# A change to a kernel

A Trainium2 kernel in raw Bass. Each change is traced through the code before it is run; then its result is given, and at the end why.

## The inputs

From the reference program:

~~~python
kernel_name = 'mk_gnn_resnorm_d4_gnn_r32_0b03c5'
~~~

The reference program's inputs, by name, type and shape:

~~~text
x: float32 [3125, 16]
src: int32 [100000]
dst: int32 [100000]
edge_attr_16: float32 [100000, 16]
edge_attr_2: float32 [100000, 2]
edge_attr_3: float32 [100000, 3]
edge_attr_48: float32 [100000, 48]
L1_gnn_fc0_w1: float32 [48, 48]
L1_gnn_fc0_b1: float32 [48]
L1_gnn_fc0_w2: float32 [48, 320]
L1_gnn_fc0_b2: float32 [320]
L1_gnn_fc1_w1: float32 [48, 48]
L1_gnn_fc1_b1: float32 [48]
L1_gnn_fc1_w2: float32 [48, 320]
L1_gnn_fc1_b2: float32 [320]
L1_gnn_bn0_gs: float32 [16]
L1_gnn_bn0_bs: float32 [16]
L1_gnn_bn0_gv: float32 [4]
L1_gnn_bn1_gs: float32 [16]
L1_gnn_bn1_bs: float32 [16]
L2_gnn_W_enet: float32 [2, 256]
L2_gnn_b_enet: float32 [256]
L2_gnn_W_root: float32 [16, 16]
L2_gnn_bias: float32 [16]
L2_gnn_gamma: float32 [16]
L2_gnn_beta: float32 [16]
L3_gnn_W1: float32 [16, 16]
L3_gnn_b1: float32 [16]
L3_gnn_W2: float32 [16, 16]
L3_gnn_b2: float32 [16]
~~~

## The kernel

This version passes the check below. Parts that the changes do not touch are left out, as marked.

~~~python
from contextlib import ExitStack
import concourse.bass as bass
from concourse import mybir
ALU = mybir.AluOpType
ACT = mybir.ActivationFunctionType
AX = mybir.AxisListType
F32 = mybir.dt.float32
BF16 = mybir.dt.bfloat16
F16 = mybir.dt.float16
I32 = mybir.dt.int32
F32R = mybir.dt.float32r
RMAX = bass.bass_isa.ReduceOp.max
P = 128
N = 3125
E = 100000
D = 16
NB = -(-N // P)
NP_ = NB * P
T = 8
SUP = T * P
NSUP = 98
EP = NSUP * SUP
PAIRS = NSUP // 2
EK = 48
NV = 4
MJ = D + NV
MF = D + 3 * NV
EPS = 1e-5
DUMP = NP_ - 1
NC = 5
NH = NB // NC
CW = NC * P
AT = 7
WPAIR = [[6, 6], [2, 6]]
EH = 64
GP = 3
OA = 5
PT = T - GP
MID = NP_ // 2
R = 4
ROUNDS = NSUP // R
MP = [2 * (MF + 1), 2 * D]
QUADS = PAIRS // 2
GW = NH * 3 * D
AW = NH * D
ABANK = 512 // AW
EW = 6 * D
EBANK = 512 // EW
BIAS = NB - 1
assert PAIRS % 2 == 1 and NSUP % 2 == 0 and NSUP % R == 2 and EP >= E and NP_ > N
def repeat(ap, axis, n):
    wide = ap.unsqueeze(axis)
    shape = list(wide.shape)
    shape[axis] = n
    return wide.broadcast_to(shape)
def build(nc, a):
    with ExitStack() as ctx:
        def sb(name, shape, dt=F32):
            return ctx.enter_context(nc.sbuf_tensor(name, shape, dt))
        def sem(name):
            return ctx.enter_context(nc.semaphore(name))
        with nc.sbuf_tensor("big", [P, 2, T, NH * MP[0]], F32R) as big, nc.sbuf_tensor("oh5", [P, 2, T, CW], F32R) as oh5:
            pass
        oht = sb("oht", [P, 2, NC, SUP], BF16)
        mk = sb("mk", [P, 2, T, GW], BF16)
        mkf = mk[:, :, :, :].rearrange("p b t n -> p b (t n)").bitcast(F32)[:, :, 0:T * AW]\
            .rearrange("p b (t n) -> p b t n", t=T)
        rest = sb("rest", [P, 2 * T * (NH * MP[0] + CW) - NC * SUP - T * GW])
        iota_h = rest[:, 0:NP_ // 2].bitcast(F16)
        REST0 = NP_ // 2 + R * SUP // 2
        VW = R * 2 * T * (3 * D + 2) // 2
# ... lines 72 to 83 left out
        src_h = sb("src_h", [P, NSUP, T])
# ... lines 85 to 93 left out
        iota_f = sb("iota_f", [P, NP_])
# ... lines 95 to 115 left out
        oh_h = sb("oh_h", [P, 2, T, NH])
# ... lines 117 to 121 left out
        vb = eat[:, :, 0:SUP // 2].bitcast(F16)
        pid_c = sb("pid_c", [P, NC])
# ... lines 124 to 164 left out
        ps = ctx.enter_context(nc.psum_tensor("ps", [P, 8, 512], F32))
        psf = ps[:, :, :].rearrange("p b n -> p (b n)")
        TBANK = [0, 1, 2, 3, 4, 6, 7]
# ... lines 168 to 214 left out
        g_in = {p: [sem(f"g_in{p}_{b}") for b in range(2 if p < 3 else R)] for p in (2, 3, 4)}
# ... lines 216 to 220 left out
        gm_done = {p: sem(f"gm_done{p}") for p in (2, 3, 4)}
        mk_done = {p: sem(f"mk_done{p}") for p in (2, 3, 4)}
# ... lines 223 to 241 left out
        tabs = [nc.dram_tensor(f"table{p}", (NP_, w), F32, kind="Internal").ap()
                for p, w in enumerate([D, MF, D, 3 * D // 2, 3 * D // 2])]
        tabw = [D, MF, D, 3 * D // 2, 3 * D // 2]
        vtab = nc.dram_tensor("vtab", (NSUP, SUP), F16, kind="Internal").ap()
# ... lines 246 to 256 left out
        def load_window(eng, s, table=None):
            word = eng.value_load((win if table is None else table)[0:1, bass.ds(s, 1)], min_val=0, max_val=(1 << 23) - 1)
            lo = eng.snap(word & 31, min_val=0, max_val=NB - 1)
            hi = eng.snap((word >> 5) & 31, min_val=1, max_val=NB)
            off = eng.snap(word >> 10, min_val=0, max_val=4096)
            return lo, hi, off
        @block.sync
        def _(sp):
# ... lines 265 to 279 left out
            for i, n in enumerate(["gs0", "bs0", "gv0", "gs1", "bs1", "bias", "gamma", "beta", "gb1"]):
                k = a[n].shape[0]
                sp.dma_start(par[:, i, 0:k], a[n].rearrange("(o k) -> o k", o=1).broadcast_to([P, k])).then_inc(s_par, 16)
            sp.dma_start(c2[:, :], a["gb2"].rearrange("(o k) -> o k", o=1).broadcast_to([P, D])).then_inc(s_par, 16)
            def store_table(p):
                sp.wait_ge(s_tabr, p + 1)
                rows = tab[:, :, 0:tabw[p]] if p < 3 else tabbf
                sp.dma_start(tabs[p].rearrange("(q p) f -> p q f", p=P), rows).then_inc(s_tab, 16)
            def load_idx(p, b, s):
                sp.dma_start(idx[:, b, :], gidxv[p][bass.ds(s, 1), :, :].rearrange("o p t -> p (o t)")).then_inc(idx_in[p][b], 16)
            def load_eat(l, b, s):
                sp.dma_start(eat[0:2 * EK, b, 0:SUP // 2], a["eat"][bass.ds(s, 1), :, :].rearrange("o k n -> k (o n)")).then_inc(eat_in[l][b], 16)
            for p in range(2):
                for b in range(2):
# ... lines 294 to 301 left out
                if p == 1:
                    sp.wait_ge(s_rowv, 1)
                    sp.dma_start(vtab, row_v).then_inc(s_vtab, 16)
                with sp.Fori(1, PAIRS) as i:
                    for b in range(2):
# ... lines 307 to 311 left out
            def load_vb(p, k, s):
                sp.dma_start(vb[:, k, :], vtab[bass.ds(s, 1), :].broadcast_to([P, SUP])).then_inc(vb_in[p][k], 16)
            def refill(p, i, k):
                sp.wait_ge(g_in[p][k], i * 16 * T)
                load_idx(p, k, i * 4 + 2 * k)
                sp.wait_ge(oht_done[p], (i * 2 + k - 1) * NC)
                load_vb(p, k, i * 4 + 2 * k + 1)
            sp.wait_ge(h_mm[1], NSUP)
            for k in range(2):
                load_vb(2, k, 2 * k + 1)
                for h in range(2):
                    sp.wait_ge(gl_in[1][k][h], PAIRS * 16 * (T // 2))
                load_idx(2, k, 2 * k)
            store_table(2)
            with sp.Fori(1, QUADS) as i:
                for k in range(2):
                    refill(2, i, k)
            refill(2, QUADS, 0)
            def load_tail(p, b, s):
                sp.dma_start(vb[:, b, 0:PT * P], vtab[bass.ds(s, 1), GP * P:SUP].broadcast_to([P, PT * P]))\
                    .then_inc(vb_in[p][b], 16)
            for p in (3, 4):
                sp.wait_ge(oht_done[p - 1], (PAIRS if p == 3 else NSUP) * NC)
                for b in range(2):
                    load_tail(p, b, b)
                for r in range(R):
                    if p == 3 and r < 2:
                        sp.wait_ge(g_in[2][r], (QUADS + 1 - r) * 16 * T)
                    elif p == 4:
                        sp.wait_ge(g_in[3][r], (ROUNDS + (1 if r < 2 else 0)) * 16 * GP)
                    load_idx(p, r, r)
                store_table(p)
                def refill_ring(i, r, more):
                    s = i * R + r
                    if more:
                        sp.wait_ge(g_in[p][r], (i + 1) * 16 * GP)
                        load_idx(p, r, s + R)
                    sp.wait_ge(oht_done[p], s * NC + NC)
                    load_tail(p, r % 2, s + 2)
                with sp.Fori(0, ROUNDS - 1) as i:
                    for r in range(R):
                        refill_ring(i, r, True)
                for r in range(R):
                    refill_ring(ROUNDS - 1, r, r < 2)
            sp.wait_ge(s_fin, 1)
            full = N // P
            sp.dma_start(a["out"][0:full * P, :].rearrange("(q p) f -> p q f", p=P), x[:, 0:full, :]).then_inc(s_out, 16)
            sp.dma_start(a["out"][full * P:N, :], x[0:N - full * P, full, :]).then_inc(s_out, 16)
            sp.wait_ge(s_out, 32)
            sp.wait_ge(s_tab, 16 * 5)
        @block.gpsimd
        def _(pool):
            nc.gpsimd.iota(iota_i[:, :], [[1, NP_]], base=0, channel_multiplier=0).then_inc(s_iota, 1)
            nc.gpsimd.iota(pid_i[:, :], [[0, 1]], base=0, channel_multiplier=1).then_inc(s_iota, 1)
# ... lines 366 to 369 left out
            def rest_of(j, r):
                pool.wait_ge(ea_hi, j + 1)
                nc.gpsimd.tensor_tensor(ea16[:, r, :, :, :], ea16[:, r, :, :, :], vals[:, r, :, :, 0:D],
                                        ALU.subtract).then_inc(ea_rest, 1)
            def low_part(j, r):
                pool.wait_ge(ea_mid, j + 1)
                nc.gpsimd.tensor_tensor(vals[:, r, :, :, 2 * D + 1:3 * D + 1], ea16[:, r, :, :, :],
                                        vals[:, r, :, :, D + 1:2 * D + 1], ALU.subtract).then_inc(ea_lo, 1)
            rest_of(0, 0)
            with pool.Fori(0, PAIRS // R) as i:
                for r in range(R):
                    rest_of(i * R + (r + 1), (r + 1) % R)
                    low_part(i * R + r, r)
            low_part(PAIRS - 1, 0)
            def gather(p, b, seen):
                pool.sem_inc(s_step, 1)
                pool.wait_ge(idx_in[p][b], seen * 16)
                pool.sem_inc(s_step, 1)
                for t in range(T if p == 2 else GP):
                    nc.gpsimd.indirect_dma_start(
                        out=(gb if p == 2 else gr)[:, b, t, 0:tabw[p]], out_offset=None, in_=tabs[p],
                        in_offset=bass.IndirectOffsetOnAxis(ap=idx[:, b, t:t + 1], axis=0)).then_inc(g_in[p][b], 16)
            def gather_half(p, b, seen, h):
                pool.sem_inc(s_step, 1)
                if h == 0:
                    pool.wait_ge(idx_in[p][b], seen * 16)
                    pool.sem_inc(s_step, 1)
                for t in range(h * (T // 2), (h + 1) * (T // 2)):
                    nc.gpsimd.indirect_dma_start(
                        out=gb[:, b, t, 0:tabw[p]], out_offset=None, in_=tabs[p],
                        in_offset=bass.IndirectOffsetOnAxis(ap=idx[:, b, t:t + 1], axis=0)).then_inc(gl_in[p][b][h], 16)
            for p in range(2):
                pool.wait_ge(s_tab, 16 * (p + 1))
                for b in range(2):
                    for h in range(2):
                        gather_half(p, b, 1, h)
                with pool.Fori(1, PAIRS) as i:
# ... lines 407 to 410 left out
            def gather_pair(i, k):
                pool.wait_ge(vp_done, (i * 2 + k) * 6 + 1)
                gather(2, k, i + 1)
# ... lines 414 to 420 left out
                def gather_ring(i, r):
                    pool.wait_ge(sc_done[p], i * R + r + 1)
                    gather(p, r, i + 1)
# ... lines 424 to 429 left out
        def _(act):
            taken = [0]
            def root(out, in_):
                act.wait_ge(s_sqi, taken[0] + 1)
                nc.scalar.activation(out, in_, ACT.Sqrt).then_inc(s_sqo, 1)
                taken[0] += 1
            def node_root():
                root(r1_root[:, :], r1[:, :])
            def stat_root():
                root(sv_root[:, :], sv[:, 0:D])
            def load_pair(i, r):
                act.wait_ge(ea_lo, i * R + r + 1)
                act.sem_inc(s_turn, 1)
                for b in range(2):
                    nc.scalar.dma_start(ea16[:, r, b, :, :].rearrange("p t f -> p (t f)"),
                                        e16[bass.ds(i * 2 * R + 2 * r + b, 1), :, :].rearrange("o p f -> p (o f)")).then_inc(ea_in[r], 16)
            def high_part(j, r, seen):
                act.wait_ge(ea_in[r], seen * 32)
                act.wait_ge(row_used[0], j + 1)
                nc.scalar.activation(vals[:, r, :, :, 0:D], ea16[:, r, :, :, :], ACT.Copy).then_inc(ea_hi, 1)
            def mid_part(j, r):
                act.wait_ge(ea_rest, j + 1)
                nc.scalar.activation(vals[:, r, :, :, D + 1:2 * D + 1], ea16[:, r, :, :, :], ACT.Copy).then_inc(ea_mid, 1)
# ... lines 453 to 475 left out
            for l in range(2):
                def hidden(s, b):
                    act.wait_ge(h_mm[l], s + 1)
                    nc.scalar.activation(ht[0:EH + EK + 1, b, 0:SUP // 2], ps[0:EH + EK + 1, 5, :], ACT.Relu,
                                         bias=b1[l][0:EH + EK + 1, 0:1]).then_inc(h_act[l], 1)
                def source_onehots(s, b, h):
                    t0, t1 = 4 * h, min(4 * h + 4, AT)
                    for t in range(t0, t1):
                        nc.scalar.activation(oh5[:, b, t, :], iota_f[:, 0:CW], ACT.Abs,
                                             bias=src_n[:, bass.ds(s, 1), t]).then_inc(a_abs[l], 1)
                    act.wait_ge(a_abs[l], s * AT + t1)
                    nc.scalar.activation(oh5[:, b, t0:t1, :], oh5[:, b, t0:t1, :].bitcast(F32),
                                         ACT.Relu, bias=ones[:, 0:1], scale=-1.0).then_inc(a_done[l], 1)
                def step(s, b, first, last):
                    if not first:
                        act.wait_ge(sc_mm[l], s * T - 4)
                    source_onehots(s, b, 0)
                    if not last:
                        if not (first and b == 0):
                            act.wait_ge(w_mm[l], s * 4)
                        hidden(s + 1, 1 - b)
                    if not first:
                        act.wait_ge(sc_mm[l], s * T)
                    source_onehots(s, b, 1)
# ... lines 500 to 523 left out
            for p in (3, 4):
                def window_onehots(i, r):
                    s = i * R + r
                    lo, hi, off = load_window(act, s)
                    with act.Fori(lo, hi) as c:
                        c = nc.s_assert_within(c, 0, NB - 1, skip_runtime_bounds_check_because="a block index out of the window table")
                        turn = act.snap((off + c) & (R - 1), min_val=0, max_val=R - 1)
                        act.wait_ge(of_used[p], off + c + 1)
                        act.sem_inc(s_turn, 1)
                        for t in range(OA):
                            oh = oh_f[:, bass.ds(turn, 1), t, :].rearrange("p o n -> p (o n)")
                            nc.scalar.activation(oh, iota_h[:, bass.ds(c * P, P)], ACT.Abs,
                                                 bias=dst_f[:, bass.ds(s, 1), t], scale=-1.0).then_inc(of_abs[p], 1)
                        act.wait_ge(of_abs[p], (off + c) * OA + OA)
                        act.sem_inc(s_turn, 1)
                        oh = oh_f[:, bass.ds(turn, 1), 0:OA, :].rearrange("p o t n -> p (o t n)")
                        nc.scalar.activation(oh, oh, ACT.Relu, bias=ones[:, 0:1], scale=-1.0).then_inc(of_ready[p], 1)
# ... lines 541 to 553 left out
        def _(pe):
            def zero_bank(bk):
                return nc.tensor.matmul(ps[:, bk, :], zeros[:, 0:P], zeros[:, :], start=True, stop=False, skip_group_check=True)
            def pair_windows(w, j, rhs_of, out_of):
                lo, hi, off = load_window(pe, j, win2)
                with pe.Fori(lo, hi) as c:
                    c = nc.s_assert_within(c, 0, NB - 1, skip_runtime_bounds_check_because="a block index out of the window table")
                    out = out_of(c)
                    for h in range(2):
                        pe.wait_ge(oh_ready[w][h], off + c + 1)
                        for t in range(T):
                            mm = nc.tensor.matmul(out, oh_r[:, h, t, :], rhs_of(h, t),
                                                  start=False, stop=False, skip_group_check=True)
                        mm.then_inc(oh_used[w][h], 1)
            def partition_sum(k):
                pe.wait_ge(s_str, k + 1)
                nc.tensor.matmul(ps[:, 5, 0:32], ones[:, :], stat[:, :], start=True, stop=True,
                                 skip_group_check=True).then_inc(s_sts, 1)
            def node_product(k, rows, n, wts):
                F = P // n
# ... lines 574 to 576 left out
                def group_products(j):
                    pe.wait_ge(s_nmc, nm_banks[k] + j + 1)
                    for u in range(4 * j, min(4 * j + 4, groups)):
                        m = min(n, NB - u * n)
                        mm = nc.tensor.matmul(ps[:, 5, 64 + u * n * D:64 + (u * n + m) * D], xt[0:m * F, u, :],
                                              wts[0:m * F, 0:m * D], start=True, stop=True, skip_group_check=True)
                    return mm
# ... lines 584 to 601 left out
            def mean_step(j, r):
                lo, hi, off = load_window(pe, j, win2)
                pe.wait_ge(ea_lo, j + (R + 1))
                with pe.Fori(lo, hi) as c:
                    c = nc.s_assert_within(c, 0, NB - 1, skip_runtime_bounds_check_because="a block index out of the window table")
                    at = pe.snap(c * 64, min_val=0, max_val=(NB - 1) * 64)
                    for h in range(2):
                        pe.wait_ge(oh_ready[0][h], off + c + 1)
                        for t in range(T):
                            mm = nc.tensor.matmul(psf[:, bass.ds(at, 3 * D + 1)], oh_p[:, h, :, t],
                                                  vals[:, r, h, t, 0:3 * D + 1], start=False, stop=False, skip_group_check=True)
                        mm.then_inc(oh_used[0][h], 1)
                nc.tensor.matmul(ps[:, 6, 0:32], zeros[:, 0:P], zeros[:, 0:32], start=True, stop=True)\
                    .then_inc(row_used[0], 1)
# ... lines 616 to 618 left out
            mean_step(PAIRS - 1, 0)
            nc.tensor.matmul(ps[:, 6, 0:32], zeros[:, 0:P], zeros[:, 0:32], start=True, stop=True).then_inc(s_accd, 1)
            pe.wait_ge(s_par, 16 * 21)
            for l in range(2):
                W = NH * MP[l]
# ... lines 624 to 630 left out
                def scatter_tile(s, b, t):
                    if t % 4 == 0:
                        pe.wait_ge(o_done[l], s * 2 + (t // 4 + 1))
                        pe.wait_ge(a_done[l], s * 2 + (t // 4 + 1))
                    if t == AT:
                        pe.wait_ge(l_done[l], s * 2 + 2)
                    for c in range(NC):
                        out = ps[:, c, 0:W] if l == 0 else ps[:, c // 3, (c % 3) * W:(c % 3 + 1) * W]
                        mm = nc.tensor.matmul(out, oh5[:, b, t, c * P:(c + 1) * P], big[:, b, t, 0:W],
                                              start=False, stop=False, skip_group_check=True)
                    mm.then_inc(sc_mm[l], 1)
                def hidden(s, b, n):
                    pe.wait_ge(eat_in[l][b], n * 16)
                    nc.tensor.matmul(ps[:, 5, :], w1[l][:, :], eat[:, b, 0:SUP // 2],
                                     start=True, stop=True).then_inc(h_mm[l], 1)
                def weights(s, b, t, first):
                    if t == 0:
                        pe.wait_ge(h_act[l], s + 1)
                    back = 1 if l == 0 else 2
                    if t % 2 == 0 and not (first and b == 0 and t // 2 < back):
                        pe.wait_ge(p_done[l], s * 4 + (t // 2 + 1 - back))
                    c = t % 2
                    mm = nc.tensor.matmul(ps[:, WPAIR[l][t // 2 % 2] + c, 0:MJ * D],
                                          ht[:, b, (t // 2) * P:(t // 2 + 1) * P], w2[l][:, c, :], start=True, stop=True)
                    if t % 2 == 1:
                        mm.then_inc(w_mm[l], 1)
                def step(s, b, n, first, last):
                    for g in range(T // 2):
                        weights(s, b, 2 * g, first)
                        weights(s, b, 2 * g + 1, first)
                        for t in (2 * g, 2 * g + 1):
                            if t < 4 and not first:
                                scatter_tile(s - 2, b, t + 4)
                            if t >= 4 and not (first and b == 0):
                                scatter_tile(s - 1, 1 - b, t - 4)
                        if g == 2 and not last:
                            pe.wait_ge(h_act[l], s + 1)
                            hidden(s + 1, 1 - b, n + b)
# ... lines 669 to 678 left out
                for t in range(T):
                    scatter_tile(NSUP - 1, 1, t)
                nc.tensor.matmul(ps[:, 7, 0:32], zeros[:, 0:P], zeros[:, 0:32], start=True, stop=True).then_inc(s_accd, 1)
                if l == 0:
                    for k in range(3):
# ... lines 684 to 691 left out
            def gather_rows(j, k, g):
                if g == 0:
                    pe.wait_ge(oht_done[2], j * NC + NC)
                pe.wait_ge(mk_done[2], j * 2 + g + 2)
                for u in range(4):
                    e = (4 * g + u) * P
                    for c in range(NC):
                        for part in range(3):
                            mm = nc.tensor.matmul(ps[:, 5 + g, u * AW:(u + 1) * AW], oht[:, k, c, e:e + P],
                                                  tabk[:, c, part, :, :], start=(c + part == 0),
                                                  stop=(c == NC - 1 and part == 2), skip_group_check=True)
                mm.then_inc(gm_done[2], 1)
            def edge_step(j, i, k, ahead):
                if ahead:
                    gather_rows(j + 1, 1 - k, 0)
                    gather_rows(j + 1, 1 - k, 1)
                pe.wait_ge(vl_done, j * 2 + 4)
                pair_windows(1, j, lambda b, t: v96[:, b, t, :, :].rearrange("p k f -> p (k f)"),
                             lambda c: psf[:, bass.ds(pe.snap(c * EW + ((c * 52) >> 8) * (512 - EBANK * EW),
                                                              min_val=0, max_val=5 * 512 - EW), EW)])
                nc.tensor.matmul(ps[:, 7, 0:32], zeros[:, 0:P], zeros[:, 0:32], start=True, stop=True)\
                    .then_inc(row_used[1], 2)
            gather_rows(0, 0, 0)
# ... lines 715 to 718 left out
            edge_step(PAIRS - 1, QUADS, 0, False)
            nc.tensor.matmul(ps[:, 7, 0:32], zeros[:, 0:P], zeros[:, 0:32], start=True, stop=True).then_inc(s_accd, 1)
            node_product(0, lambda q, m: acc[:, q:q + m, :].rearrange("p q f -> p (q f)"), 2, wst)
            for k in range(5, 7):
                partition_sum(k)
            node_product(1, lambda q, m: x[:, q:q + m, :].rearrange("p q f -> p (q f)"), P // D, gw1)
            for p in (3, 4):
                for bk in range(5):
                    zero_bank(bk)
                pe.wait_ge(s_node, p + 1)
                pe.sem_inc(gm_done[p], 3)
                pe.sem_inc(sc_done[p], R)
                def sums_of(c):
                    at = pe.snap(c * AW + ((c * 43) >> 8) * (512 - ABANK * AW), min_val=0, max_val=5 * 512 - AW)
                    return at
                def gather_tiles(s, b):
                    pe.wait_ge(oht_done[p], s * NC + NC)
                    for g in range(3):
                        pe.wait_ge(mk_done[p], s * 3 + (g + 1))
                        for t in range(2 * g, min(2 * g + 2, PT)):
                            for c in range(NC):
                                mm = nc.tensor.matmul(ps[:, 5 + g, (t % 2) * GW:(t % 2 + 1) * GW],
                                                      oht[:, b, c, t * P:(t + 1) * P], tabc[:, c, :, :],
                                                      start=(c == 0), stop=(c == NC - 1), skip_group_check=True)
                        mm.then_inc(gm_done[p], 1)
                def idle_matmul():
                    return nc.tensor.matmul(ps[:, 4, 480:512], zeros[:, 0:P], zeros[:, 0:32], start=False, stop=False,
                                            skip_group_check=True)
                def scatter_tiles(at, ohs, r):
                    for t in range(T):
                        if t < GP:
                            mm = nc.tensor.matmul(psf[:, bass.ds(at, 3 * D)], ohs(t), gr[:, r, t, 0:3 * D // 2].bitcast(BF16),
                                                  start=False, stop=False, skip_group_check=True)
                        else:
                            for n in range(3):
                                mm = nc.tensor.matmul(psf[:, bass.ds(at, AW)], ohs(t), mk[:, r % 2, t - GP, n * AW:(n + 1) * AW],
                                                      start=False, stop=False, skip_group_check=True)
                    return mm
                def step(i, r, ahead):
                    s = i * R + r
                    if ahead:
                        gather_tiles(s + 1, 1 - r % 2)
                    lo, hi, off = load_window(pe, s)
                    pe.wait_ge(g_in[p][r], (i + 1) * 16 * GP)
                    pe.wait_ge(mk_done[p], s * 3 + 6)
                    with pe.Fori(lo, hi) as c:
                        c = nc.s_assert_within(c, 0, NB - 1, skip_runtime_bounds_check_because="a block index out of the window table")
                        turn = pe.snap((off + c) & (R - 1), min_val=0, max_val=R - 1)
                        pe.wait_ge(of_ready[p], off + c + 1)
                        pe.wait_ge(od_ready[p], off + c + 1)
                        scatter_tiles(sums_of(c), lambda t: oh_f[:, bass.ds(turn, 1), t, :].rearrange("p o n -> p (o n)"), r)                            .then_inc(of_used[p], 1)
                    idle_matmul().then_inc(sc_done[p], 1)
                gather_tiles(0, 0)
                with pe.Fori(0, ROUNDS) as i:
                    for r in range(R):
                        step(i, r, True)
                for r in range(2):
                    step(ROUNDS, r, r == 0)
                idle_matmul().then_inc(s_accd, 1)
                if p == 3:
                    node_product(2, lambda q, m: hh[:, q:q + m, :].rearrange("p q f -> p (q f)"), P // D, gw2)
        @block.vector
        def _(dve):
            V = nc.vector
            chain = [0]
            def link(ins):
                chain[0] += 1
                ins.then_inc(s_dve, 1)
                dve.wait_ge(s_dve, chain[0])
            def bc(ap, n):
                return repeat(ap, len(ap.shape), n)
            roots = [1]
            def square_root(v, root, tmp, k):
                dve.wait_ge(s_sqo, k)
                link(V.tensor_scalar(tmp, root, 1e-30, None, ALU.max))
                link(V.reciprocal(tmp, tmp))
                link(V.tensor_tensor(tmp, tmp, v, ALU.mult))
                link(V.tensor_tensor(root, root, tmp, ALU.add))
                link(V.tensor_scalar(root, root, 0.5, None, ALU.mult))
# ... lines 798 to 844 left out
            V.memset(sm[:, :], 0.0).then_inc(s_setup, 1)
            def one_sup(ap3, s):
                return ap3[:, bass.ds(s, 1), :].rearrange("p o t -> p (o t)")
            def pair_onehots(w, j):
                lo, hi, off = load_window(dve, j, win2)
                with dve.Fori(lo, hi) as c:
                    c = nc.s_assert_within(c, 0, NB - 1, skip_runtime_bounds_check_because="a block index out of the window table")
                    for h in range(2):
                        dve.wait_ge(oh_used[w][h], off + c + 1)
                        cols = repeat(iota_f[:, bass.ds(c * P, P)], 1, T)
                        V.tensor_tensor(oh_r[:, h, :, :], bc(one_sup(dst_f, j * 2 + h), P), cols,
                                        ALU.is_equal).then_inc(oh_ready[w][h], 1)
# ... lines 857 to 870 left out
            def layer_norm(xx):
                link(V.tensor_reduce(r1[:, :], xx, AX.X, ALU.add))
                link(V.tensor_scalar(r1[:, :], r1[:, :], 1.0 / D, None, ALU.mult))
                link(V.tensor_tensor(xx, xx, bc(r1[:, :], D), ALU.subtract))
                link(V.tensor_tensor(t2[:, :, 0:D], xx, xx, ALU.mult))
                link(V.tensor_reduce(r1[:, :], t2[:, :, 0:D], AX.X, ALU.add))
                roots[0] += 1
                V.tensor_scalar(r1[:, :], r1[:, :], 1.0 / D, EPS, ALU.mult, ALU.add).then_inc(s_sqi, 1)
                square_root(r1[:, :], r1_root[:, :], r1_t[:, :], roots[0])
                link(V.reciprocal(r1[:, :], r1_root[:, :]))
                link(V.tensor_tensor(xx, xx, bc(r1[:, :], D), ALU.mult))
            def table_parts(rows):
                link(V.tensor_copy(tabb[:, :, 0, :], rows))
                link(V.tensor_tensor(t2[:, :, 0:D], rows, tabb[:, :, 0, :], ALU.subtract))
                link(V.tensor_copy(tabb[:, :, 1, :], t2[:, :, 0:D]))
                link(V.tensor_tensor(t2[:, :, 0:D], t2[:, :, 0:D], tabb[:, :, 1, :], ALU.subtract))
                link(V.tensor_copy(tabb[:, :, 2, :], t2[:, :, 0:D]))
            stats = [0]
            def node_sum(src, n):
                V.tensor_reduce(stat[:, 0:n], src.rearrange("p q f -> p f q"), AX.X, ALU.add).then_inc(s_str, 1)
                stats[0] += 1
                dve.wait_ge(s_sts, stats[0])
            def over_nodes(ap, f):
                return repeat(ap, 1, NB)
# ... lines 895 to 947 left out
            for l in range(2):
                p = l
                W = MF if l == 0 else D
                L = W + 1 if l == 0 else W
                J_ = MJ if l == 0 else D
                m0 = NV if l == 0 else 0
                def products_of(s, b, g, first):
                    dve.wait_ge(w_mm[l], s * 4 + g + 1)
                    if g % 2 == 0 and not (first and b == 0):
                        dve.wait_ge(r_done[l], s * 2 + (g // 2 - 1))
                    xin = gb[:, b, 2 * g:2 * g + 2, 0:D] if l == 0 else gb[:, b, 2 * g:2 * g + 2, 12:32]
                    k = WPAIR[l][g % 2]
                    wv = ps[:, k:k + 2, 0:MJ * D].rearrange("p t (j i) -> p t j i", j=J_)
                    pv = prod[:, 2 * g:2 * g + 2, :].rearrange("p t (j i) -> p t j i", j=J_)
                    V.tensor_tensor(pv, wv, repeat(xin, 2, J_), ALU.mult).then_inc(p_done[l], 1)
                def reduce_half(s, b, h, first):
                    dve.wait_ge(p_done[l], s * 4 + 2 * h + 2)
                    if not first:
                        dve.wait_ge(m_lo[l], s * 2 + (h - 3))
                    pv = prod[:, 4 * h:4 * h + 4, :].rearrange("p t (j i) -> p t j i", j=J_)
                    V.tensor_reduce(msg[:, b, 4 * h:4 * h + 4, 0:J_], pv, AX.X, ALU.add).then_inc(r_done[l], 1)
                def vectors(s, b, h):
                    dve.wait_ge(r_done[l], s * 2 + h + 1)
                    rh = rhat[:, bass.ds(s, 1), 4 * h:4 * h + 4, :].rearrange("p o t c -> p (o t) c")
                    V.tensor_tensor(msg[:, b, 4 * h:4 * h + 4, MJ:MJ + 12].rearrange("p t (j c) -> p t j c", c=3),
                                    bc(msg[:, b, 4 * h:4 * h + 4, 0:NV], 3), repeat(rh, 2, NV),
                                    ALU.mult).then_inc(q_done[l], 1)
                def split_half(s, b, h, early):
                    if l == 0:
                        dve.wait_ge(q_done[l], s * 2 + h + 1)
                    else:
                        dve.wait_ge(r_done[l], s * 2 + h + 1)
                    if not early:
                        dve.wait_ge(o_done[l], s * 2 + (h - 3))
                    V.tensor_copy(parts[l][:, b, 4 * h:4 * h + 4, 0:W],
                                  msg[:, b, 4 * h:4 * h + 4, m0:m0 + W]).then_inc(m_hi[l], 1)
                def low_half(s, b, h):
                    dve.wait_ge(m_hi[l], s * 2 + h + 1)
                    V.tensor_tensor(parts[l][:, b, 4 * h:4 * h + 4, L:L + W], msg[:, b, 4 * h:4 * h + 4, m0:m0 + W],
                                    parts[l][:, b, 4 * h:4 * h + 4, 0:W].bitcast(F32), ALU.subtract).then_inc(m_lo[l], 1)
                def spread_half(s, b, h, early):
                    dve.wait_ge(l_done[l], s * 2 + 1)
                    dve.wait_ge(m_lo[l], s * 2 + h + 1)
                    if not early:
                        dve.wait_ge(sc_mm[l], s * T + (4 * h - 4))
                    V.tensor_tensor(big[:, b, 4 * h:4 * h + 4, 0:NH * MP[l]].rearrange("p t (h f) -> p t h f", h=NH),
                                    repeat(parts[l][:, b, 4 * h:4 * h + 4, :].bitcast(F32), 2, NH),
                                    bc(oh_h[:, b, 4 * h:4 * h + 4, :], MP[l]), ALU.mult).then_inc(o_done[l], 1)
                def step(s, b, n, first):
                    prior = not (first and b == 0)
                    dve.wait_ge(gl_in[p][b][0], n * 16 * (T // 2))
                    if l == 1:
                        dve.wait_ge(gl_in[p][b][1], n * 16 * (T // 2))
                        rh = rhat[:, bass.ds(s, 1), :, :].rearrange("p o t c -> p (o t) c")
                        V.tensor_tensor(vprod[:, :, :, :], gb[:, b, :, 0:12].rearrange("p t (j c) -> p t j c", c=3),
                                        repeat(rh, 2, NV), ALU.mult).then_inc(q_done[l], 1)
                        dve.wait_ge(q_done[l], s * 2 + 1)
                        V.tensor_reduce(gb[:, b, :, 28:32], vprod[:, :, :, :], AX.X, ALU.add).then_inc(q_done[l], 1)
                        dve.wait_ge(q_done[l], s * 2 + 2)
                    products_of(s, b, 0, first)
                    if prior:
                        split_half(s - 1, 1 - b, 1, first)
                        spread_half(s - 1, 1 - b, 0, first)
                    products_of(s, b, 1, first)
                    if prior:
                        low_half(s - 1, 1 - b, 1)
                    if not first:
                        dve.wait_ge(o_done[l], s * 2 - 2)
                    V.tensor_tensor(oh_h[:, b, :, :], bc(one_sup(src_h, s), NH), repeat(iota_f[:, 0:NH], 1, T),
                                    ALU.is_equal).then_inc(l_done[l], 1)
                    if not first:
                        dve.wait_ge(sc_mm[l], s * T)
                    V.tensor_scalar(oh5[:, b, AT, :], iota_f[:, 0:CW], src_v[:, bass.ds(s, 1), AT], None,
                                    ALU.is_equal).then_inc(l_done[l], 1)
                    reduce_half(s, b, 0, first)
                    dve.wait_ge(gl_in[p][b][1], n * 16 * (T // 2))
                    products_of(s, b, 2, first)
                    if l == 0:
                        vectors(s, b, 0)
                    if prior:
                        spread_half(s - 1, 1 - b, 1, first)
                    products_of(s, b, 3, first)
                    split_half(s, b, 0, first)
                    reduce_half(s, b, 1, first)
                    low_half(s, b, 0)
                    if l == 0:
                        vectors(s, b, 1)
# ... lines 1035 to 1094 left out
            def node_product(k, n, meanwhile):
                F = P // n
# ... lines 1097 to 1113 left out
            def scaled_table(res):
                link(V.tensor_tensor(tab[:, :, 0:D], res, bc(dinv[:, :], D), ALU.mult))
                table_parts(tab[:, :, 0:D])
                dve.sem_inc(s_tabr, 1)
            def source_onehots(j, i, k):
                s = i * 4 + 2 * k + 1
                dve.wait_ge(mk_done[2], j * 2 + 1)
                V.tensor_tensor(oh_h[:, k, :, :], bc(one_sup(src_h, s), NH), repeat(iota_f[:, 0:NH], 1, T),
                                ALU.is_equal).then_inc(hh_done[2], 1)
                dve.wait_ge(gm_done[2], j * 2 + 1)
                dve.wait_ge(vb_in[2][k], (i + 1) * 16)
                for c in range(NC):
                    V.tensor_scalar(oht[:, k, c, :], vb[:, k, :], pid_c[:, c:c + 1], None,
                                    ALU.is_equal).then_inc(oht_done[2], 1)
            def edge_network():
# ... lines 1129 to 1132 left out
                def edge_products(s, b, rows):
                    dve.wait_ge(vl_done, s + 1)
                    for k in range(2):
                        ek = ea2[:, bass.ds(s, 1), :, k].rearrange("p o t -> p (o t)")
                        V.tensor_tensor(v48[:, b, :, k * D:(k + 1) * D], rows, bc(ek, D), ALU.mult).then_inc(vp_done, 1)
                    V.tensor_copy(v48[:, b, :, 2 * D:3 * D], rows).then_inc(vp_done, 1)
                def low_parts(s, b):
                    dve.wait_ge(vp_done, s * 3 + 13)
                    dve.wait_ge(vh_done, s + 1)
                    V.tensor_tensor(v96[:, b, :, 1, :], v48[:, b, :, :], v96[:, b, :, 0, :].bitcast(F32),
                                    ALU.subtract).then_inc(vl_done, 1)
                def select_rows(j, k, g):
                    dve.wait_ge(gm_done[2], j * 2 + g + 4)
                    if g == 0:
                        dve.wait_ge(rd_done, j * 2 + 1)
                        dve.wait_ge(hh_done[2], j + 1)
                    V.tensor_tensor(mkf[:, k, 4 * g:4 * g + 4, :].rearrange("p t (h f) -> p t h f", h=NH),
                                    ps[:, 5 + g, 0:4 * AW].rearrange("p (t h f) -> p t h f", t=4, h=NH),
                                    bc(oh_h[:, k, 4 * g:4 * g + 4, :], D), ALU.mult).then_inc(mk_done[2], 1)
                    dve.wait_ge(mk_done[2], j * 2 + g + 4)
                    if g == 0:
                        dve.wait_ge(vp_done, j * 6 + 4)
                    V.tensor_reduce(gx[:, k, 4 * g:4 * g + 4, :],
                                    mkf[:, k, 4 * g:4 * g + 4, :].rearrange("p t (h f) -> p t f h", h=NH),
                                    AX.X, ALU.add).then_inc(rd_done, 1)
                def step(j, i, k, ahead):
                    s = i * 4 + 2 * k
                    if ahead:
                        source_onehots(j + 1, i + k, 1 - k)
                    dve.wait_ge(g_in[2][k], (i + 1) * 16 * T)
                    edge_products(s, 0, gb[:, k, :, 0:D])
                    select_rows(j, k, 0)
                    low_parts(s, 0)
                    select_rows(j, k, 1)
                    dve.wait_ge(rd_done, j * 2 + 5)
                    edge_products(s + 1, 1, gx[:, k, :, :])
                    low_parts(s + 1, 1)
                    pair_onehots(1, j)
                source_onehots(0, 0, 0)
                with dve.Fori(0, QUADS) as i:
                    for k in range(2):
                        step(i * 2 + k, i, k, True)
                step(PAIRS - 1, QUADS, 0, False)
            def tile_onehots(p, s, b, n, first):
                if not first:
                    dve.wait_ge(mk_done[p], s * 3)
                V.tensor_tensor(oh_h[:, b, 0:PT, :], bc(one_sup(src_h, s)[:, GP:T], NH), repeat(iota_f[:, 0:NH], 1, PT),
                                ALU.is_equal).then_inc(hh_done[p], 1)
                if not first:
                    dve.wait_ge(gm_done[p], s * 3)
                dve.wait_ge(vb_in[p][b], n * 16)
                for c in range(NC):
                    V.tensor_scalar(oht[:, b, c, 0:PT * P], vb[:, b, 0:PT * P], pid_c[:, c:c + 1], None,
                                    ALU.is_equal).then_inc(oht_done[p], 1)
            def convolution(p):
                dve.sem_inc(mk_done[p], 3)
                def select_rows(s, b):
                    dve.wait_ge(sc_done[p], s + 3)
                    dve.wait_ge(hh_done[p], s + 1)
                    for g in range(3):
                        n = min(2, PT - 2 * g)
                        dve.wait_ge(gm_done[p], s * 3 + (g + 4))
                        V.tensor_tensor(mk[:, b, 2 * g:2 * g + n, :].rearrange("p t (h n) -> p t h n", h=NH),
                                        ps[:, 5 + g, 0:n * GW].rearrange("p (t h n) -> p t h n", t=n, h=NH),
                                        bc(oh_h[:, b, 2 * g:2 * g + n, :], 3 * D), ALU.mult).then_inc(mk_done[p], 1)
                def window_onehots(s, bounds):
                    lo, hi, off = bounds
                    with dve.Fori(lo, hi) as c:
                        c = nc.s_assert_within(c, 0, NB - 1, skip_runtime_bounds_check_because="a block index out of the window table")
                        turn = dve.snap((off + c) & (R - 1), min_val=0, max_val=R - 1)
                        dve.wait_ge(of_used[p], off + c + 1)
                        oh = oh_f[:, bass.ds(turn, 1), OA:T, :].rearrange("p o t n -> p (o t) n")
                        V.tensor_tensor(oh, bc(one_sup(dst_f, s)[:, OA:T], P), repeat(iota_h[:, bass.ds(c * P, P)], 1, T - OA),
                                        ALU.is_equal).then_inc(od_ready[p], 1)
                def step(i, r, more):
                    s = i * R + r
                    if more:
                        tile_onehots(p, s + 2, r % 2, i * 2 + (r // 2 + 2), False)
                    if more or r == 0:
                        bounds = load_window(dve, s + 1)
                        select_rows(s + 1, 1 - r % 2)
                        window_onehots(s + 1, bounds)
                dve.sem_inc(od_ready[p], BIAS)
                tile_onehots(p, 1, 1, 1, True)
                select_rows(0, 0)
                window_onehots(0, load_window(dve, 0))
                with dve.Fori(0, ROUNDS) as i:
                    for r in range(R):
                        step(i, r, True)
                for r in range(2):
                    step(ROUNDS, r, False)
            for p in range(2, 5):
                if p == 2:
# ... lines 1226 to 1238 left out
                    def shift_nodes():
                        link(V.tensor_scalar(iota_h[:, :], iota_f[:, :], -float(MID), None, ALU.add))
                        link(V.tensor_scalar(dst_f[:, :, :], dst_f[:, :, :], -float(MID), None, ALU.add))
                        dve.sem_inc(s_shift, 1)
# ... lines 1243 to 1256 left out
                else:
# ... lines 1258 to 1264 left out
                    V.tensor_tensor(t1[:, :, 0:D], t2[:, :, 0:D],
                                    over_nodes(par[:, C1, :] if p == 3 else c2[:, :], D), ALU.add).then_inc(s_thi, 1)
                    dve.wait_ge(s_th, p - 2)
                    if p == 3:
# ... lines 1269 to 1277 left out
def kernel(**inputs):
# ... lines 1279 to 1283 left out
    def pad_rows(v, n, fill=0):
        out = np.full((n,) + v.shape[1:], fill, v.dtype)
        out[:v.shape[0]] = v
        return out
# ... lines 1288 to 1316 left out
    def diagonal(w, n):
        k, f = w.shape
        out = np.zeros((n * k, n * f), w.dtype)
        for i in range(n):
            out[i * k:(i + 1) * k, i * f:(i + 1) * f] = w
        return out
# ... lines 1323 to 1332 left out
    for name, v in arrays.items():
        v = np.ascontiguousarray(v)
        feeds[f"in_{name}"] = v
        aps[name] = nc.dram_tensor(f"in_{name}", v.shape, mb.dt.from_np(v.dtype), kind="ExternalInput").ap()
    aps["out"] = nc.dram_tensor("out_x", (N, D), mb.dt.float32, kind="ExternalOutput").ap()
# ... lines 1338 to 1341 left out
~~~

## The check

Each version is built for the chip and then run in the instruction-level simulator with its race detector on. The run must end, and the outputs must be finite and agree with the reference within bounds. A version can fail by a data race, a semaphore race, a deadlock, NaN or inf, wrong values, a read of memory that it has not written, or a refusal by the build. The simulator fills memory that was never written with NaN and refuses most reads of bytes that still belong to an earlier tile.

## Change 1, to the kernel above

~~~diff
--- before.py
+++ after.py
@@ -33,9 +33,11 @@
 AT = 7
 WPAIR = [[6, 6], [2, 6]]
 EH = 64
-GP = 3
+GPS = (3, 4)
+GP = min(GPS)
 OA = 5
-PT = T - GP
+TAIL = [T - n for n in GPS]
+GROUPS = [[2, 2, n - 4] for n in TAIL]
 MID = NP_ // 2
 R = 4
 ROUNDS = NSUP // R
@@ -328,7 +330,8 @@
                     refill(2, i, k)
             refill(2, QUADS, 0)
             def load_tail(p, b, s):
-                sp.dma_start(vb[:, b, 0:PT * P], vtab[bass.ds(s, 1), GP * P:SUP].broadcast_to([P, PT * P]))\
+                n = TAIL[b]
+                sp.dma_start(vb[:, b, 0:n * P], vtab[bass.ds(s, 1), SUP - n * P:SUP].broadcast_to([P, n * P]))\
                     .then_inc(vb_in[p][b], 16)
             for p in (3, 4):
                 sp.wait_ge(oht_done[p - 1], (PAIRS if p == 3 else NSUP) * NC)
@@ -338,13 +341,13 @@
                     if p == 3 and r < 2:
                         sp.wait_ge(g_in[2][r], (QUADS + 1 - r) * 16 * T)
                     elif p == 4:
-                        sp.wait_ge(g_in[3][r], (ROUNDS + (1 if r < 2 else 0)) * 16 * GP)
+                        sp.wait_ge(g_in[3][r], (ROUNDS + (1 if r < 2 else 0)) * 16 * GPS[r % 2])
                     load_idx(p, r, r)
                 store_table(p)
                 def refill_ring(i, r, more):
                     s = i * R + r
                     if more:
-                        sp.wait_ge(g_in[p][r], (i + 1) * 16 * GP)
+                        sp.wait_ge(g_in[p][r], (i + 1) * 16 * GPS[r % 2])
                         load_idx(p, r, s + R)
                     sp.wait_ge(oht_done[p], s * NC + NC)
                     load_tail(p, r % 2, s + 2)
@@ -385,7 +388,7 @@
                 pool.sem_inc(s_step, 1)
                 pool.wait_ge(idx_in[p][b], seen * 16)
                 pool.sem_inc(s_step, 1)
-                for t in range(T if p == 2 else GP):
+                for t in range(T if p == 2 else GPS[b % 2]):
                     nc.gpsimd.indirect_dma_start(
                         out=(gb if p == 2 else gr)[:, b, t, 0:tabw[p]], out_offset=None, in_=tabs[p],
                         in_offset=bass.IndirectOffsetOnAxis(ap=idx[:, b, t:t + 1], axis=0)).then_inc(g_in[p][b], 16)
@@ -734,24 +737,26 @@
                 def gather_tiles(s, b):
                     pe.wait_ge(oht_done[p], s * NC + NC)
                     for g in range(3):
+                        if GROUPS[b][g] == 0:
+                            continue
                         pe.wait_ge(mk_done[p], s * 3 + (g + 1))
-                        for t in range(2 * g, min(2 * g + 2, PT)):
+                        for t in range(2 * g, 2 * g + GROUPS[b][g]):
                             for c in range(NC):
                                 mm = nc.tensor.matmul(ps[:, 5 + g, (t % 2) * GW:(t % 2 + 1) * GW],
                                                       oht[:, b, c, t * P:(t + 1) * P], tabc[:, c, :, :],
                                                       start=(c == 0), stop=(c == NC - 1), skip_group_check=True)
-                        mm.then_inc(gm_done[p], 1)
+                        mm.then_inc(gm_done[p], 2 if g == 1 and GROUPS[b][2] == 0 else 1)
                 def idle_matmul():
                     return nc.tensor.matmul(ps[:, 4, 480:512], zeros[:, 0:P], zeros[:, 0:32], start=False, stop=False,
                                             skip_group_check=True)
                 def scatter_tiles(at, ohs, r):
                     for t in range(T):
-                        if t < GP:
+                        if t < GPS[r % 2]:
                             mm = nc.tensor.matmul(psf[:, bass.ds(at, 3 * D)], ohs(t), gr[:, r, t, 0:3 * D // 2].bitcast(BF16),
                                                   start=False, stop=False, skip_group_check=True)
                         else:
                             for n in range(3):
-                                mm = nc.tensor.matmul(psf[:, bass.ds(at, AW)], ohs(t), mk[:, r % 2, t - GP, n * AW:(n + 1) * AW],
+                                mm = nc.tensor.matmul(psf[:, bass.ds(at, AW)], ohs(t), mk[:, r % 2, t - GPS[r % 2], n * AW:(n + 1) * AW],
                                                       start=False, stop=False, skip_group_check=True)
                     return mm
                 def step(i, r, ahead):
@@ -759,7 +764,7 @@
                     if ahead:
                         gather_tiles(s + 1, 1 - r % 2)
                     lo, hi, off = load_window(pe, s)
-                    pe.wait_ge(g_in[p][r], (i + 1) * 16 * GP)
+                    pe.wait_ge(g_in[p][r], (i + 1) * 16 * GPS[r % 2])
                     pe.wait_ge(mk_done[p], s * 3 + 6)
                     with pe.Fori(lo, hi) as c:
                         c = nc.s_assert_within(c, 0, NB - 1, skip_runtime_bounds_check_because="a block index out of the window table")
@@ -1176,13 +1181,14 @@
             def tile_onehots(p, s, b, n, first):
                 if not first:
                     dve.wait_ge(mk_done[p], s * 3)
-                V.tensor_tensor(oh_h[:, b, 0:PT, :], bc(one_sup(src_h, s)[:, GP:T], NH), repeat(iota_f[:, 0:NH], 1, PT),
+                m = TAIL[b]
+                V.tensor_tensor(oh_h[:, b, 0:m, :], bc(one_sup(src_h, s)[:, T - m:T], NH), repeat(iota_f[:, 0:NH], 1, m),
                                 ALU.is_equal).then_inc(hh_done[p], 1)
                 if not first:
                     dve.wait_ge(gm_done[p], s * 3)
                 dve.wait_ge(vb_in[p][b], n * 16)
                 for c in range(NC):
-                    V.tensor_scalar(oht[:, b, c, 0:PT * P], vb[:, b, 0:PT * P], pid_c[:, c:c + 1], None,
+                    V.tensor_scalar(oht[:, b, c, 0:m * P], vb[:, b, 0:m * P], pid_c[:, c:c + 1], None,
                                     ALU.is_equal).then_inc(oht_done[p], 1)
             def convolution(p):
                 dve.sem_inc(mk_done[p], 3)
@@ -1190,11 +1196,13 @@
                     dve.wait_ge(sc_done[p], s + 3)
                     dve.wait_ge(hh_done[p], s + 1)
                     for g in range(3):
-                        n = min(2, PT - 2 * g)
+                        n = GROUPS[b][g]
+                        if n == 0:
+                            continue
                         dve.wait_ge(gm_done[p], s * 3 + (g + 4))
                         V.tensor_tensor(mk[:, b, 2 * g:2 * g + n, :].rearrange("p t (h n) -> p t h n", h=NH),
                                         ps[:, 5 + g, 0:n * GW].rearrange("p (t h n) -> p t h n", t=n, h=NH),
-                                        bc(oh_h[:, b, 2 * g:2 * g + n, :], 3 * D), ALU.mult).then_inc(mk_done[p], 1)
+                                        bc(oh_h[:, b, 2 * g:2 * g + n, :], 3 * D), ALU.mult).then_inc(mk_done[p], 2 if g == 1 and GROUPS[b][2] == 0 else 1)
                 def window_onehots(s, bounds):
                     lo, hi, off = bounds
                     with dve.Fori(lo, hi) as c:
~~~

### Trace

1. Hunks in order.
 - Constants: GPS=(3,4), GP=min=3, TAIL=[5,4], GROUPS=[[2,2,1],[2,2,0]]; PT is removed.
 - SP `load_tail`: width and start of the `vb`/`vtab` slices, by parity b.
 - SP waits on `g_in[3][r]` and `g_in[p][r]`: factor GPS[r % 2].
 - Pool `gather`: number of indirect DMAs into `gr[:, b, t]`.
 - PE `gather_tiles`: groups per parity, banks 5 to 7, `gm_done` increment of 2 in one case.
 - PE `scatter_tiles`: boundary between `gr` and `mk` operands. PE `step`: wait on `g_in`.
 - DVE `tile_onehots`: widths of `oh_h`, `oht`, `vb`, `src_h`.
 - DVE `select_rows`: groups, and `mk_done` increment of 2.

2. Parity first: does every function pick the same tail length for one super s? s = i*R + r with R = 4, so s % 2 = r % 2. SP loads `load_tail(p, b, b)` and then `load_tail(p, r % 2, s + 2)`. DVE uses `tile_onehots(p, 1, 1, 1, True)`, `tile_onehots(p, s + 2, r % 2, ...)` and `select_rows(s + 1, 1 - r % 2)`. PE uses `gather_tiles(0, 0)` and `gather_tiles(s + 1, 1 - r % 2)`. Pool's ring slot r gives GPS[r % 2]. In all the printed calls b equals s % 2. The `tile_onehots` call for super 0 is left out.

3. Bytes of `vb` and `vtab`. For b=0, n=5: `vb[:, 0, 0:640]` from columns 1024-640=384 to 1024, which is the old GP*P. For b=1, n=4: 512 columns from 512. DVE reads `vb[:, b, 0:m * P]` with m=TAIL[b], so 640 and 512. Every byte read was written by the same load, and one DMA still gives 16, so `vb_in` counts of n*16 hold. Super 1: tile columns 0..511 of `oht[:, 1]` are edge tiles 4..7, and `src_h[..., T - m:T]` is 4..7 too. They agree.

4. `g_in` counts. Slot 1 receives 4 DMAs per trip, 64 per trip; PE waits `(i + 1) * 16 * GPS[r % 2]`: 64, 128, and for i=24 1600. Slot 0 receives 48 per trip: 48 up to 25*48=1200. ROUNDS = 24, and r<2 has 25 trips. SP's `refill_ring` uses the same product, and the p=4 prologue waits 25*64=1600 for r=1 and 24*64=1536 for r=3. All are the full totals of the gathers issued so far, so all the data has landed and the index row may be overwritten. In the Trainium skill (DMA page) only the full increment means the data landed; that is what is awaited.

5. `gm_done`. PE adds 3 at the start. Even s: 1+1+1. Odd s: group 0 adds 1, group 1 adds 2, group 2 is skipped. Each super gives 3, so 3+3s before super s.
 - s=0: DVE waits 4, 5, 6; PE reaches 4, 5, 6.
 - s=1: DVE waits 7, 8; PE reaches 7, then 9. The wait for 8 is met only by group 1's last matmul, which carries the jump.
 - s=2: waits 10, 11, 12; PE reaches 10, 11, 12.
 - s=97: waits 295, 296; PE reaches 295, 297.
 `tile_onehots` waits `gm_done >= s * 3`: for s=3 that is 9, which arrives when super 1's group 1 ended, so `oht[:, 1]` is free. Matmuls finish in program order on TensorE, so the last matmul's increment covers the group.

6. `mk_done`. DVE adds 3, then 1,1,1 or 1,2.
 - PE s=0 waits 1, 2, 3: met by the initial 3.
 - s=1 waits 4, 5: DVE after super 0's groups gives 4, 5. Bank 5 and bank 6 have been read.
 - s=2 waits 7, 8, 9: DVE super 1 gives 7 after group 0 and 9 after group 1. The wait for 8 is met by group 1's read of bank 6. Bank 7 waits 9; its last reader was super 0's group 2, earlier on the same counter.
 - s=97 waits 292, 293: super 96 gives 292, 293, 294.
 Can PE write bank 7 while DVE reads it? Super 2's group 2 needs 9, which lies above 6, the value after super 0's read. That is closed by `pe.wait_ge(mk_done[p], s * 3 + (g + 1))`.
 The scatter waits `s * 3 + 6`: s=1 needs 9, the value after group 1, when all of `mk[:, 1, 0:4]` is written. `tile_onehots` for s=3 waits 9, after both reads of `oh_h[:, 1]`.

7. Could the jump of 2 be a semaphore race? Each of the two semaphores has one incrementing engine, PE for `gm_done` and DVE for `mk_done`, and each wait is met by a definite instruction of that queue. Increments of 2 on an engine instruction already occur in `.then_inc(row_used[1], 2)`. No second source appears.

8. Deadlock? For super 1 DVE needs PE's `gather_tiles(1)`, which PE issues in step 0 before waiting for super 0's scatter. PE's group 1 needs super 0's selection, already made. For super 2, PE in step 1 needs 9 from DVE's `select_rows(1)`, which needs `sc_done >= 4`, the initial R, and gm 7, 8, available from step 0. No cycle. The tail step r=1 in ROUNDS has `ahead` false and DVE's `more or r == 0` is false, in agreement.

9. Operands in the scatter. Odd super: t=0..3 reads `gr[:, r, t]`, t=4..7 reads `mk[:, 1, 0..3]`. Group 1 fills mk tiles 2 and 3 and nothing reads tile 4. Even super: t=3..7 reads mk 0..4, group 2 (n=1) fills tile 4. `ohs(t)` still uses all eight tiles. PSUM groups keep `start=(c == 0)` with columns (t % 2)*240, so 480 columns fit a bank. Edges moved from the one-hot route to the gather route carry the same three bf16 parts, so values should be unchanged.

10. Slot reuse: Pool waits `sc_done >= i * R + r + 1`. With R=4 preset, that means super s-4's scatter is done, and it includes the reads of tile 3 of `gr`. Order holds for the fourth DMA too.

11. Is `gr[:, r, 3]` inside `gr`? The allocation or view of `gr` lies in left-out lines. If its tile count were GP, now 3, index 3 would be out of range; if it is T, it fits. GP is kept although no printed line but its own definition uses it, so a left-out line may. Likewise any left-out use of PT would be an undefined name. Neither can be decided here. The index rows are loaded whole by `load_idx`; `gidxv[3]` for tile 3 is built in left-out code.

12. Weighing: the counts for both parities balance to 3 per super, and bank reuse, `oht`, `oh_h`, `mk`, `vb` and the gathers are ordered by the printed waits. The riskiest new access is the fourth gathered tile `gr[:, r, 3]`; its ordering is closed by `pe.wait_ge(g_in[p][r], (i + 1) * 16 * GPS[r % 2])`, while its room rests on an unseen line. The forecast is that the version should pass.

Verdict before the run: it passes the check (chance of passing: 77 in 100).

### Result

The version passed the check. It also gave the right result on a Trainium2 chip.

## Why change 1 passed

A near version failed with a semaphore race:

~~~text
SemaphoreRace: PE (I-5002) increments semaphore 205:gm_done3 from 8 to 9 and is not ordered after DVE (I-8444)'s wait for it >= 6, which can be met by PE (I-4959) (incremented it to 6) and also by this update: on hardware the wait may pass after either.
~~~

From that version to this one:

~~~diff
--- before.py
+++ after.py
@@ -37,5 +37,4 @@
 GP = min(GPS)
 OA = 5
-PT = T - GP
 TAIL = [T - n for n in GPS]
 GROUPS = [[2, 2, n - 4] for n in TAIL]
@@ -740,5 +739,4 @@
                     for g in range(3):
                         if GROUPS[b][g] == 0:
-                            pe.sem_inc(gm_done[p], 1)
                             continue
                         pe.wait_ge(mk_done[p], s * 3 + (g + 1))
@@ -748,5 +746,5 @@
                                                       oht[:, b, c, t * P:(t + 1) * P], tabc[:, c, :, :],
                                                       start=(c == 0), stop=(c == NC - 1), skip_group_check=True)
-                        mm.then_inc(gm_done[p], 1)
+                        mm.then_inc(gm_done[p], 2 if g == 1 and GROUPS[b][2] == 0 else 1)
                 def idle_matmul():
                     return nc.tensor.matmul(ps[:, 4, 480:512], zeros[:, 0:P], zeros[:, 0:32], start=False, stop=False,
@@ -1201,10 +1199,9 @@
                         n = GROUPS[b][g]
                         if n == 0:
-                            dve.sem_inc(mk_done[p], 1)
                             continue
                         dve.wait_ge(gm_done[p], s * 3 + (g + 4))
                         V.tensor_tensor(mk[:, b, 2 * g:2 * g + n, :].rearrange("p t (h n) -> p t h n", h=NH),
                                         ps[:, 5 + g, 0:n * GW].rearrange("p (t h n) -> p t h n", t=n, h=NH),
-                                        bc(oh_h[:, b, 2 * g:2 * g + n, :], 3 * D), ALU.mult).then_inc(mk_done[p], 1)
+                                        bc(oh_h[:, b, 2 * g:2 * g + n, :], 3 * D), ALU.mult).then_inc(mk_done[p], 2 if g == 1 and GROUPS[b][2] == 0 else 1)
                 def window_onehots(s, bounds):
                     lo, hi, off = bounds
~~~

The place most easily broken is the odd super's missing third group: `gm_done` must still gain 3 per super, yet no matmul stands for the third step. `mm.then_inc(gm_done[p], 2 if g == 1 and GROUPS[b][2] == 0 else 1)` puts both steps on group 1's last matmul.

Counted from the preset 3, super 0 gives 4, 5, 6 and super 1 gives 7, then 9. DVE waits for 6 in `select_rows(0, 0)`, before it reads bank 7, and again in `tile_onehots` for super 2, before it overwrites `oht[:, 0]`; both waits are meant to be met by super 0's group 2, and the message does not say which of them is I-8444.

The near version instead ran `pe.sem_inc(gm_done[p], 1)` in the skipped group. There super 1 gives 7, 8, then 9, so the update "from 8 to 9" (I-5002) is by this count that `sem_inc`, and I-4959, which brings the count to 6, is super 0's last group 2 matmul.

The Trainium skill's PSUM page gives the rule: a sequencer-only increment waits only for dispatch of earlier instructions, while an increment attached to a matmul fires on completion. Matmuls complete in program order. So the loose increment could supply the sixth count while group 2 was still running, and DVE could read bank 7 early. The message states that the wait may pass after either. The near version's effect on a chip is not run.

The trace in hindsight. Step 5 decided it: it counts 7, then 9, for super 1, places the jump on group 1's last matmul, and rests on in-order completion of matmuls.

Step 7's reason, "one incrementing engine", is true but too thin on its own: in the near version's printed lines PE is also the only engine that increments `gm_done`, and it raced. The instruction type that carries the increment separates the two versions.

Steps 2 and 11 leave lines that are not printed open: the `tile_onehots` call for super 0, the room for `gr[:, r, 3]`, a left-out use of `PT`, and `gidxv[3]`. The pass and the right result on the chip settle these doubts.

To carry over. When a group of matmuls is skipped but its semaphore count must be kept, check that the make-up increment sits on a matmul that completes, not on a bare `sem_inc` that is ordered neither after an earlier wait that did not count it nor after the increments which that wait counted, and recount each wait across the skipped value.
